# A change to a kernel

A Trainium2 kernel in Tile for eight cores. Each change is traced through the code before it is run; then its result is given, and at the end why.

## The inputs

From the reference program:

~~~python
kernel_name = 'mk_sandwich_d1_jaxref_r8_7b3f67'
_drawn_inputs = setup_float32
def setup_float32(seed: int=0):
    np.random.seed(seed)
    _w = jnp.asarray
    def _L0_attn_setup():
        import jax, jax.numpy as jnp
        import numpy as np
        B, S, D, H, HD = (2, 256, 128, 16, 64)
        key = jax.random.key(0)
        ks = jax.random.split(key, 5)
        sc = 1.0 / np.sqrt(D)
        return {'x': jax.random.normal(ks[0], (B, S, D), jnp.float32), 'Wq': jax.random.normal(ks[1], (D, H, HD), jnp.float32) * sc, 'bq': jnp.zeros((H, HD), jnp.float32), 'Wk': jax.random.normal(ks[2], (D, H, HD), jnp.float32) * sc, 'bk': jnp.zeros((H, HD), jnp.float32), 'Wv': jax.random.normal(ks[3], (D, H, HD), jnp.float32) * sc, 'bv': jnp.zeros((H, HD), jnp.float32), 'Wo': jax.random.normal(ks[4], (H, HD, D), jnp.float32) * (1.0 / np.sqrt(H * HD)), 'bo': jnp.zeros((D,), jnp.float32)}
    _L0_attn_in = _L0_attn_setup()
    def _L0_ffn_setup():
        import jax, jax.numpy as jnp
        import numpy as np
        D_MODEL, D_FF, RANK = (128, 512, 32)
        B, S = (4, 512)
        key = jax.random.key(0)
        ks = jax.random.split(key, 7)
        return {'x': jax.random.normal(ks[0], (B, S, D_MODEL), dtype=jnp.float32), 'U1': jax.random.normal(ks[1], (D_MODEL, RANK), dtype=jnp.float32) * 0.02, 'V1': jax.random.normal(ks[2], (RANK, D_FF), dtype=jnp.float32) * 0.02, 'b1': jnp.zeros((D_FF,), dtype=jnp.float32), 'U2': jax.random.normal(ks[3], (D_FF, RANK), dtype=jnp.float32) * 0.02, 'V2': jax.random.normal(ks[4], (RANK, D_MODEL), dtype=jnp.float32) * 0.02, 'b2': jnp.zeros((D_MODEL,), dtype=jnp.float32)}
    _L0_ffn_in = _L0_ffn_setup()
    _d = {'L0_attn_x': _L0_attn_in['x'], 'L0_attn_Wq': _L0_attn_in['Wq'], 'L0_attn_bq': _L0_attn_in['bq'], 'L0_attn_Wk': _L0_attn_in['Wk'], 'L0_attn_bk': _L0_attn_in['bk'], 'L0_attn_Wv': _L0_attn_in['Wv'], 'L0_attn_bv': _L0_attn_in['bv'], 'L0_attn_Wo': _L0_attn_in['Wo'], 'L0_attn_bo': _L0_attn_in['bo'], 'L0_ffn_U1': _L0_ffn_in['U1'], 'L0_ffn_V1': _L0_ffn_in['V1'], 'L0_ffn_b1': _L0_ffn_in['b1'], 'L0_ffn_U2': _L0_ffn_in['U2'], 'L0_ffn_V2': _L0_ffn_in['V2'], 'L0_ffn_b2': _L0_ffn_in['b2']}
    _x0 = _d['L0_attn_x']
    _d['L0_attn_x'] = jax.random.normal(jax.random.fold_in(jax.random.key(0), 1), (2, 2048, 128), dtype=_x0.dtype)
    del _x0
    return _d
def setup_float32(seed=0):
    import zlib
    import numpy as np
    out = dict(_drawn_inputs(seed))
    spreads = {'L0_attn_bq': (0.0, 0.269),
     'L0_attn_bk': (0.0, 0.8),
     'L0_attn_bv': (0.0, 0.1),
     'L0_attn_bo': (0.0, 0.1),
     'L0_ffn_b1': (0.0, 0.408),
     'L0_ffn_b2': (0.0, 0.1)}
    factors = {'L0_ffn_U1': 8.0, 'L0_ffn_V1': 8.0, 'L0_ffn_U2': 3.36, 'L0_ffn_V2': 2.795}
    for name, (base, spread) in spreads.items():
        noise = np.random.default_rng([zlib.crc32(name.encode()), seed]).standard_normal(out[name].shape)
        drawn = base * np.exp(spread * noise) if base else spread * noise
        out[name] = jnp.asarray(drawn.astype(out[name].dtype))
    for name, factor in factors.items():
        out[name] = (out[name] * factor).astype(out[name].dtype)
    return out
def setup_inputs():
    return {k: jnp.asarray(v).astype(jnp.bfloat16) for k, v in setup_float32(0).items()}
~~~

## The kernel

This version passes the check below.

~~~python
import concourse.bass as bass
import concourse.tile as tile
from concourse import mybir
from concourse.masks import make_identity
F32 = mybir.dt.float32
BF16 = mybir.dt.bfloat16
I32 = mybir.dt.int32
OP = mybir.AluOpType
AF = mybir.ActivationFunctionType
AX = mybir.AxisListType
EPS = 1e-5
NB, S, D, H, HD, FF = 2, 2048, 128, 16, 64, 512
QB = 512
NT = S // QB
KT = S // 128
NCH = NB * NT
NF = NCH // 2
def input_shard_spec():
    heads = ("core_a", "core_b", "hbm")
    return {
        "L0_attn_Wq": (None, heads, None),
        "L0_attn_Wk": (None, heads, None),
        "L0_attn_Wv": (None, heads, None),
        "L0_attn_bq": (heads, None),
        "L0_attn_bk": (heads, None),
        "L0_attn_bv": (heads, None),
    }
class Kernel:
    def __init__(self, tc, ins, out):
        self.tc, self.nc, self.ins, self.out = tc, tc.nc, ins, out
    def build(self):
        tc = self.tc
        with (
            tc.sbuf_pool(name="consts", bufs=1) as self.const,
            tc.sbuf_pool(name="acts", bufs=1) as self.acts,
            tc.sbuf_pool(name="work", bufs=2) as self.work,
            tc.sbuf_pool(name="small", bufs=3) as self.small,
            tc.sbuf_pool(name="pp", bufs=18) as self.pp,
            tc.sbuf_pool(name="tree", bufs=14) as self.tree,
            tc.psum_pool(name="ps_s", bufs=2) as self.ps_s,
            tc.psum_pool(name="ps_acc", bufs=1) as self.ps_acc,
            tc.psum_pool(name="ps_m", bufs=2) as self.ps_m,
        ):
            with tc.manual_schedule():
                self.attention()
    def load_x(self, eng, b, g):
        t = self.const.tile([128, 4, D], BF16, name=f"xg{b}_{g}")
        eng.dma_start(
            out=t[:], in_=self.ins["L0_attn_x"][b, g * QB : (g + 1) * QB, :].rearrange("(p n) d -> p n d", n=4)
        )
        self.xg[b, g] = t
    def load_first(self):
        nc, const, ins = self.nc, self.const, self.ins
        self.xg, self.w, self.bqk = {}, {}, {}
        def weight(eng, nm):
            wt = const.tile([128, 128], BF16, name=f"w{nm}")
            eng.dma_start(out=wt[:], in_=ins["L0_attn_W" + nm].rearrange("d h k -> d (h k)"))
            self.w[nm] = wt
        def bias(eng, nm):
            bt = const.tile([128, 1], BF16, name=f"b{nm}")
            eng.dma_start(out=bt[:], in_=ins["L0_attn_b" + nm].rearrange("h (k o) -> (h k) o", o=1))
            self.bqk[nm] = bt
        self.load_x(nc.sync, 0, 0)
        weight(nc.scalar, "k")
        weight(nc.scalar, "q")
        bias(nc.sync, "k")
        bias(nc.sync, "q")
        self.load_x(nc.scalar, 0, 1)
        self.rows = const.tile([1, 128 + 128 + 128 + 512], BF16, name="rows")
        self.bo = self.rows[:, 128:256]
        self.b2 = self.rows[:, 256:384]
        self.b1 = self.rows[:, 384:896]
        weight(nc.scalar, "v")
        self.bvb = const.tile([128, 128], BF16, name="bvb")
        nc.sync.dma_start(
            out=self.bvb[:], in_=ins["L0_attn_bv"].rearrange("(o h) k -> o (h k)", o=1).broadcast_to([128, 128])
        )
        self.load_x(nc.sync, 0, 2)
        self.load_x(nc.sync, 0, 3)
        for g in range(NT):
            self.load_x(nc.sync, 1, g)
    def first_consts(self):
        nc, const = self.nc, self.const
        self.ident = const.tile([128, 128], BF16, name="ident")
        make_identity(nc, self.ident[:])
        self.nhalf = const.tile([128, 16], F32, name="nhalf")
        nc.gpsimd.memset(self.nhalf[:], -0.5)
        self.ones = const.tile([1, 128], BF16, name="ones")
        nc.gpsimd.memset(self.ones[:], 1.0)
        self.onec = const.tile([128, 1], BF16, name="onec")
        nc.gpsimd.memset(self.onec[:], 1.0)
    def load_late(self):
        nc, const, ins = self.nc, self.const, self.ins
        q = nc.sync
        self.wo0 = const.tile([128, 8, D], BF16, name="wo0")
        q.dma_start(out=self.wo0[:], in_=ins["L0_attn_Wo"].rearrange("(r h) k m -> (h k) r m", h=2))
        q.dma_start(out=self.bo, in_=ins["L0_attn_bo"].rearrange("(o k) -> o k", o=1))
        q.dma_start(out=self.b2, in_=ins["L0_ffn_b2"].rearrange("(o k) -> o k", o=1))
        q.dma_start(out=self.b1, in_=ins["L0_ffn_b1"].rearrange("(o k) -> o k", o=1))
        self.b1c = const.tile([128, 4], BF16, name="b1c")
        q.dma_start(out=self.b1c[:], in_=ins["L0_ffn_b1"].rearrange("(f p) -> p f", p=128))
        self.u1 = const.tile([128, 32], BF16, name="u1")
        q.dma_start(out=self.u1[:], in_=ins["L0_ffn_U1"][:, :])
        self.v1 = const.tile([32, FF], BF16, name="v1")
        q.dma_start(out=self.v1[:], in_=ins["L0_ffn_V1"][:, :])
        self.u2 = const.tile([128, 4, 32], BF16, name="u2")
        q.dma_start(out=self.u2[:], in_=ins["L0_ffn_U2"].rearrange("(f p) r -> p f r", p=128))
        self.v20 = const.tile([32, D], BF16, name="v20")
        q.dma_start(out=self.v20[:], in_=ins["L0_ffn_V2"][:, :])
        pid = q.partition_id()
        xr = ins["L0_attn_x"].rearrange("b (t p s) d -> (b t) s p d", s=8, p=64)
        self.xo = const.tile([128, NF, D], BF16, name="xo")
        for ch in range(NCH):
            f, cc = divmod(ch, 2)
            q.dma_start(
                out=self.xo[cc * 64 : cc * 64 + 64, f, :],
                in_=xr[ch, bass.ds(pid, 1), :, :].rearrange("s p d -> (s p) d"),
            )
    UNIT = 0.93
    def grab(self):
        while self.held >= 2:
            yield
        self.held += 1
    def pe(self, cost, ready=0.0):
        while ready > self.now + 0.6 or (self.pe_left < cost and not self.pe_left == self.PE_ROOM):
            yield
        self.pe_left -= cost
        return self.now + 0.6 + (self.PE_ROOM - self.pe_left) + 0.2
    PE_ROOM = 0.45
    def dv(self, cost, ready=0.0):
        while ready > max(self.qv, self.now) + 0.15 or self.qv > self.now + 1.3:
            yield
        self.qv = max(self.qv, self.now, ready) + cost
        return self.qv + 0.1
    def po(self, cost, ready=0.0):
        while ready > max(self.qg, self.now) + 0.3 or self.qg > self.now + 2.5:
            yield
        self.qg = max(self.qg, self.now, ready) + cost
        return self.qg + 0.1
    def until(self, ready):
        while ready > self.now:
            yield
    def drop(self):
        self.held -= 1
    def mm_tile(self, shape, dtype, name):
        return self.ps_m.tile(shape, dtype, name=name, tag="m")
    def centred(self, src, shape, name):
        nc, const = self.nc, self.const
        dst = const.tile(shape, BF16, name=name)
        n = shape[1] if len(shape) == 3 else 1
        m = const.tile([shape[0], n, 1], F32, name=name + "m")
        s3 = src if len(shape) == 3 else src.unsqueeze(1)
        d3 = dst[:] if len(shape) == 3 else dst[:].unsqueeze(1)
        nc.vector.tensor_reduce(out=m[:, :, 0], in_=s3, op=OP.add, axis=AX.X)
        nc.vector.scalar_tensor_tensor(
            d3, m[:].broadcast_to([shape[0], n, D]), -1.0 / D, s3, OP.mult, OP.add
        )
        return dst
    def prep_weights(self):
        nc, const = self.nc, self.const
        yield from self.dv(2.5)
        self.wo = self.centred(self.wo0[:], [128, 8, D], "wo")
        yield
        yield from self.dv(1.8)
        self.v2 = self.centred(self.v20[:], [32, D], "v2")
        self.bo_c = self.centred(self.bo, [1, D], "boc")
        self.b2_c = self.centred(self.b2, [1, D], "b2c")
        yield from self.grab()
        t = yield from self.pe(0.4)
        ps = self.mm_tile([32, 5, 128], BF16, "pt")
        nc.tensor.transpose(ps[:, 0, :], self.u1[:], self.ident[:])
        for f in range(4):
            nc.tensor.transpose(ps[:, 1 + f, :], self.u2[:, f, :], self.ident[:])
        ut = const.tile([32, 5, 128], BF16, name="ut")
        t = yield from self.dv(0.65, t)
        nc.vector.tensor_copy(ut[:], ps[:])
        self.drop()
        yield from self.grab()
        t1 = yield from self.pe(0.3, t)
        self.w1 = const.tile([128, FF], BF16, name="w1")
        ps = self.mm_tile([128, FF], F32, "pw1")
        nc.tensor.matmul(ps[:], lhsT=ut[:, 0, :], rhs=self.v1[:], start=True, stop=True)
        yield from self.dv(0.65, t1)
        nc.vector.tensor_copy(self.w1[:], ps[:])
        self.drop()
        yield from self.grab()
        t = yield from self.pe(0.4, t)
        self.w2 = const.tile([128, 4, D], BF16, name="w2")
        ps = self.mm_tile([128, 4, D], F32, "pw2")
        for f in range(4):
            nc.tensor.matmul(ps[:, f, :], lhsT=ut[:, 1 + f, :], rhs=self.v2[:], start=True, stop=True)
        yield from self.dv(1.3, t)
        nc.vector.tensor_copy(self.w2[:], ps[:])
        self.w2h = const.tile([128, 4, D], BF16, name="w2h")
        nc.vector.tensor_scalar(self.w2h[:], ps[:], 0.5, None, OP.mult)
        self.drop()
    def norm_stats(self, srcs, parts, tag):
        nc, sm, v = self.nc, self.small, self.nc.vector
        n = len(srcs)
        st = sm.tile([128, n, 6], F32, name="st", tag="st" + tag)
        mv = sm.tile([128, n, 2], F32, name="mv", tag="mv" + tag)
        r = sm.tile([128, 2, n], F32, name="rs", tag="rs" + tag)
        for i, s in enumerate(srcs):
            v.bn_stats(st[:parts, i, :], s)
        for i in range(n):
            v.bn_aggr(mv[:parts, i, :], st[:parts, i, :])
        v.tensor_scalar(r[:parts, 0, :], mv[:parts, :, 1], EPS, None, OP.add)
        nc.gpsimd.tensor_tensor(r[:parts, 1, :], r[:parts, 0, :], self.nhalf[:parts, :n], OP.pow)
        return mv[:parts, :, 0], r[:parts, 1, :]
    def neg_shift(self, mean, r, tag):
        nb = self.small.tile([128, 4], F32, name="nb", tag="nb" + tag)
        n = mean.shape[-1]
        self.nc.vector.scalar_tensor_tensor(nb[:, :n], mean, -1.0, r, OP.mult, OP.mult)
        return nb
    def group_stats(self, b, g):
        xg = self.xg[b, g]
        self.st[b, g] = self.norm_stats([xg[:, n, :] for n in range(4)], 128, "x")
    def group_nb(self, b, g):
        self.nb[b, g] = self.neg_shift(*self.st[b, g], "x")
    def group_norm(self, b, g, eng):
        r, nb = self.st[b, g][1], self.nb[b, g]
        xn = self.work.tile([128, 4, D], BF16, name="xn", tag="xn", bufs=4)
        for n in range(4):
            eng.tensor_scalar(
                xn[:, n, :], self.xg[b, g][:, n, :], r[:, n : n + 1], nb[:, n : n + 1], OP.mult, OP.add
            )
        self.xn[b, g] = xn
    def group_T(self, b, g):
        ps = self.mm_tile([128, 4, 128], BF16, "pxT")
        for n in range(4):
            self.nc.tensor.transpose(ps[:, n, :], self.xn[b, g][:, n, :], self.ident[:])
        return ps
    def group_T_evac(self, b, g, ps):
        dst = self.xnT[b][:, g * QB : (g + 1) * QB].rearrange("d (p n) -> d n p", n=4)
        self.nc.vector.tensor_copy(dst, ps[:])
    def proj_qk(self, b, g, nm):
        ps = self.mm_tile([128, QB], F32, "pqk")
        self.nc.tensor.matmul(
            ps[:], lhsT=self.w[nm][:], rhs=self.xnT[b][:, g * QB : (g + 1) * QB], start=True, stop=True
        )
        return ps
    def proj_qk_evac(self, b, g, nm, ps, on_act=False):
        dst = (self.qT if nm == "q" else self.kT)[b, g]
        self.ready.add((nm, b, g))
        if on_act:
            self.nc.scalar.activation(dst[:], ps[:], AF.Identity, bias=self.bqk[nm][:], scale=1.0)
        else:
            self.nc.vector.tensor_scalar(dst[:], ps[:], self.bqk[nm][:], None, OP.add)
    def proj_v(self, b, g):
        nc = self.nc
        ps = self.mm_tile([128, 4, 128], F32, "pv")
        for n in range(4):
            k = g * 4 + n
            nc.tensor.matmul(
                ps[:, n, :], lhsT=self.xnT[b][:, k * 128 : (k + 1) * 128], rhs=self.w["v"][:], start=True, stop=True
            )
        return ps
    def proj_v_evac(self, b, g, ps):
        self.nc.vector.tensor_tensor(
            self.vv[b, g][:], ps[:], self.bvb[:].unsqueeze(1).broadcast_to([128, 4, 128]), OP.add
        )
        self.ready.add(("v", b, g))
    def group(self, b, g, q_too=True):
        t = 0.0
        if (b, g) not in self.st:
            t = yield from self.dv(1.35)
            self.group_stats(b, g)
            self.qg = max(self.qg, self.now, t) + 1.0
            t = self.qg + 0.1
        if (b, g) not in self.xn:
            t = yield from self.dv(0.1, t)
            self.group_nb(b, g)
            t = yield from self.po(1.7, t)
            self.group_norm(b, g, self.nc.gpsimd)
        yield from self.grab()
        t = yield from self.pe(0.35, t)
        ps = self.group_T(b, g)
        t = yield from self.dv(0.62, t)
        self.group_T_evac(b, g, ps)
        self.drop()
        yield from self.grab()
        tk = yield from self.pe(0.28, t)
        ps = self.proj_qk(b, g, "k")
        yield from self.dv(0.66, tk)
        self.proj_qk_evac(b, g, "k", ps)
        self.drop()
        yield from self.grab()
        tv = yield from self.pe(0.35, t)
        ps = self.proj_v(b, g)
        yield from self.dv(0.66, tv)
        self.proj_v_evac(b, g, ps)
        self.drop()
        if q_too:
            yield from self.group_q(b, g)
    def group_q(self, b, g):
        yield from self.grab()
        t = yield from self.pe(0.28)
        ps = self.proj_qk(b, g, "q")
        yield from self.dv(0.66, t)
        self.proj_qk_evac(b, g, "q", ps)
        self.drop()
    def qk_mm(self, s, ch, j, h, m):
        b, t = divmod(ch, NT)
        k = self.kT[b, j // 4]
        c0 = (j % 4) * 128 + 64 * m
        hs = slice(64 * h, 64 * h + 64)
        self.nc.tensor.matmul(
            s[64 * m : 64 * m + 64, h, :],
            lhsT=k[hs, c0 : c0 + 64],
            rhs=self.qT[b, t][hs, :],
            start=True,
            stop=True,
            tile_position=(64 * h, 64 * m),
        )
    def av_mm(self, acc, ch, j, p, h, m):
        v = self.vv[ch // NT, j // 4]
        ms = slice(64 * m, 64 * m + 64)
        hs = slice(64 * h, 64 * h + 64)
        self.nc.tensor.matmul(
            acc[m][hs, :],
            lhsT=v[ms, j % 4, hs],
            rhs=p[ms, h, :],
            start=(j == 0),
            stop=(j == KT - 1),
            tile_position=(64 * m, 64 * h),
        )
    def av(self, acc, ch, j, p):
        for h in range(2):
            for m in range(2):
                self.av_mm(acc, ch, j, p, h, m)
    def den_mm(self, den, leaves, k):
        t, h = divmod(k, 2)
        n = len(leaves)
        for i, lf in enumerate(leaves):
            self.nc.tensor.matmul(
                den[:, k : k + 1],
                lhsT=lf[:, h, t * 128 : t * 128 + 128],
                rhs=self.onec[:],
                start=i == 0,
                stop=i == n - 1,
            )
    def scale_rows(self, den):
        nc = self.nc
        rd = self.small.tile([128, 8], BF16, name="rd", tag="rd")
        with nc.allow_low_precision("softmax denominators feed a bf16 product"):
            nc.vector.reciprocal(rd[:], den[:])
        return rd
    def widen(self, rd):
        rx = self.small.tile([128, 8, 64], BF16, name="rx", tag="rx")
        self.nc.gpsimd.tensor_copy(rx[:], rd[:].unsqueeze(2).broadcast_to([128, 8, 64]))
        return rx
    def spread(self, rd):
        rb = self.mm_tile([128, 4, 128], F32, "rb")
        for t in range(4):
            self.nc.tensor.matmul(
                rb[:, t, :],
                lhsT=rd[:, 2 * t : 2 * t + 2, :].rearrange("p h c -> p (h c)"),
                rhs=self.ident[:],
                start=True,
                stop=True,
            )
        return rb
    def finish(self, ch, o, t_o):
        u0 = self.u
        while len(self.leaves[ch]) < 7:
            yield
        u1 = self.u
        yield from self.grab()
        den = self.mm_tile([128, 8], F32, "den")
        for t in range(4):
            for k in (2 * t, 2 * t + 1):
                e = yield from self.pe(0.22, self.leaf_at[ch])
                self.den_mm(den, self.leaves[ch], k)
        e = yield from self.dv(0.12, e)
        rd = self.scale_rows(den)
        self.drop()
        e = yield from self.po(0.5, e)
        rx = self.widen(rd)
        yield from self.grab()
        e = yield from self.pe(0.35, e)
        rb = self.spread(rx)
        e = yield from self.dv(0.65, max(e, t_o))
        ot = self.scaled(rb, o)
        self.drop()
        yield from self.po(0.1, e)
        self.exchange(ch, ot)
        print("FIN", ch, u0, u1, self.u, round(self.now, 1), round(self.qv, 1), round(self.qg, 1))
        if ch % 2 == 1:
            yield from self.ffn(ch // 2, e + 2.5)
    def exchange(self, ch, ot):
        f, cc = divmod(ch, 2)
        sem = self.cc.sems[ch]
        self.cc.remote_dma_broadcast_einops(
            self.recv[f][:, :, cc * 64 : cc * 64 + 64], ot[:], remote_sem=sem, rearrange="R q S c -> S q R c"
        )
        self.cc.wait_inc(sem, 16, acquire=[self.recv[f][:, :, cc * 64 : cc * 64 + 64]])
    def rows_stats(self, src, ready):
        t = yield from self.dv(0.55, ready)
        res = self.norm_stats([src], 128, "f")
        self.qg = max(self.qg, self.now, t) + 0.55
        return res, self.qg + 0.1
    def ffn(self, f, t):
        nc = self.nc
        v, g = nc.vector, nc.gpsimd
        n = 128
        recv = self.recv[f]
        yield from self.grab()
        t = yield from self.pe(0.45, t)
        y = self.mm_tile([n, D], F32, "y")
        nc.tensor.matmul(y[:], lhsT=self.ones[:, :n], rhs=self.bo_c[:], start=True, stop=False)
        for c in range(8):
            nc.tensor.matmul(y[:], lhsT=recv[:, c, :], rhs=self.wo[:, c, :], start=False, stop=(c == 7))
            if c == 3:
                t = yield from self.pe(0.3)
        (_, rs), t = yield from self.rows_stats(y[:], t)
        x1 = self.work.tile([128, D], F32, name="x1", tag="x1")
        t = yield from self.dv(0.27, t)
        v.scalar_tensor_tensor(x1[:], y[:], rs, self.xo[:, f, :], OP.mult, OP.add)
        self.drop()
        (mean, rs), t = yield from self.rows_stats(x1[:], t)
        xn = self.work.tile([128, D], BF16, name="xn2", tag="xn2")
        t = yield from self.dv(0.27, t)
        v.tensor_scalar(xn[:], x1[:], mean, rs, OP.subtract, OP.mult)
        yield from self.grab()
        t = yield from self.pe(0.1, t)
        pt = self.mm_tile([128, n], BF16, "pt2")
        nc.tensor.transpose(pt[:], xn[:], self.ident[:])
        xnT = self.work.tile([128, n], BF16, name="xn2T", tag="xn2T")
        t = yield from self.dv(0.15, t)
        v.tensor_copy(xnT[:], pt[:])
        self.drop()
        yield from self.grab()
        u = self.mm_tile([128, 4, n], F32, "u")
        for k in range(4):
            t1 = yield from self.pe(0.18, t)
            nc.tensor.matmul(u[:, k, :], lhsT=self.w1[:, k * 128 : k * 128 + 128], rhs=xnT[:], start=True, stop=True)
        uh = self.work.tile([128, 4, n], F32, name="uh", tag="uh")
        t = yield from self.dv(0.62, t1)
        v.tensor_tensor(uh[:], u[:], self.b1c[:].unsqueeze(2).broadcast_to([128, 4, n]), OP.add)
        self.drop()
        t = yield from self.po(3.4, t)
        z = self.work.tile([128, 4, n], F32, name="z", tag="z")
        c = 0.7978845608028654
        g.tensor_tensor(z[:], uh[:], uh[:], OP.mult)
        g.tensor_scalar(z[:], z[:], 0.044715 * c, c, OP.mult, OP.add)
        g.tensor_tensor(z[:], z[:], uh[:], OP.mult)
        yield from self.until(t)
        nc.scalar.activation(z[:], z[:], AF.Tanh)
        self.now += 0.52
        gl = self.work.tile([128, 4, n], BF16, name="gl", tag="gl")
        t = yield from self.dv(0.62, self.now + 0.1)
        v.scalar_tensor_tensor(gl[:], z[:], 1.0, uh[:], OP.add, OP.mult)
        yield from self.grab()
        t = yield from self.pe(0.35, t)
        fp = self.mm_tile([n, D], F32, "fp")
        nc.tensor.matmul(fp[:], lhsT=self.ones[:, :n], rhs=self.b2_c[:], start=True, stop=False)
        for k in range(4):
            nc.tensor.matmul(fp[:], lhsT=gl[:, k, :], rhs=self.w2h[:, k, :], start=False, stop=(k == 3))
        (_, rs), t = yield from self.rows_stats(fp[:], t)
        fin = self.work.tile([128, D], BF16, name="fin", tag="fin")
        t = yield from self.dv(0.27, t)
        v.scalar_tensor_tensor(fin[:], fp[:], rs, x1[:], OP.mult, OP.add)
        self.drop()
        yield from self.po(0.1, t)
        self.gather(f, fin)
        print("FFN", f, self.u)
        yield from self.until(t + 3)
        self.store(f, (nc.sync, nc.sync))
    def gather(self, f, fin):
        sem = self.cc.sems[NCH + f]
        self.cc.remote_dma_broadcast_einops(self.every[f][:], fin[:], remote_sem=sem, repeat="R p f -> S p R f")
        self.cc.wait_inc(sem, 16, acquire=[self.every[f][:]])
    def store(self, f, engs):
        for i, eng in enumerate(engs):
            b, t = divmod(2 * f + i, NT)
            eng.dma_start(
                out=self.out[b, t * QB : (t + 1) * QB, :].rearrange("(p s) d -> p s d", s=8),
                in_=self.every[f][i * 64 : i * 64 + 64],
            )
    def scaled(self, rb, o):
        ot = self.work.tile([128, 8, 64], BF16, name="ot", tag="ot")
        self.nc.vector.tensor_tensor(
            ot[:].rearrange("p s c -> p c s"),
            rb[:].rearrange("p t (c s) -> p (t c) s", s=8),
            o[:].rearrange("p (c s) -> p c s", s=8),
            OP.mult,
        )
        return ot
    def heat(self, n):
        for _ in range(n):
            self.nc.tensor.matmul(self.hot, lhsT=self.warm[:, 0:128], rhs=self.warm[:], start=True, stop=True)
    def tail_den(self, leaves, first=False, last=False):
        for i, lf in enumerate(leaves):
            for k in range(8):
                t, h = divmod(k, 2)
                self.nc.tensor.matmul(
                    self.tden[:, k : k + 1],
                    lhsT=lf[:, h, t * 128 : t * 128 + 128],
                    rhs=self.onec[:],
                    start=first and i == 0 and k == 0,
                    stop=last and i == len(leaves) - 1 and k == 7,
                )
    def tail(self, acc):
        nc = self.nc
        v, g, te = nc.vector, nc.gpsimd, nc.tensor
        f, n = NF - 1, 128
        s0 = self.ps_s.tile([128, 2, QB], F32, name="s", tag="s")
        s1 = self.ps_s.tile([128, 2, QB], F32, name="s", tag="s")
        y, u = s0[:, 0, 0:128], s0[:, 1, :].rearrange("p (k n) -> p k n", k=4)
        fp, self.hot = s1[:, 0, 0:128], s1[:, 1, :]
        a0 = self.work.tile([128, QB], F32, name="a0", tag="a0")
        nc.scalar.activation(a0[:], acc[0][:], AF.Copy)
        rd = self.small.tile([128, 8], BF16, name="rd", tag="rd")
        with nc.allow_low_precision("softmax denominators feed a bf16 product"):
            v.reciprocal(rd[:], self.tden[:])
        o = self.work.tile([128, QB], F32, name="o", tag="o")
        v.tensor_tensor(o[:], acc[1][:], a0[:], OP.add)
        rx = self.small.tile([128, 8, 64], BF16, name="rx", tag="rx")
        nc.scalar.activation(rx[:], rd[:].unsqueeze(2).broadcast_to([128, 8, 64]), AF.Copy)
        nc.scalar.preload_act_table(AF.Gelu_apprx_tanh)
        te.matmul(y, lhsT=self.ones[:, :n], rhs=self.bo_c[:], start=True, stop=False)
        te.matmul(fp, lhsT=self.ones[:, :n], rhs=self.b2_c[:], start=True, stop=False)
        for k in range(4):
            te.matmul(
                u[:, k, :], lhsT=self.b1[:, k * 128 : k * 128 + 128], rhs=self.ones[:, :n], start=(k == 0), stop=False
            )
        rb = self.spread(rx)
        ot = self.scaled(rb, o)
        self.exchange(NCH - 1, ot)
        self.heat(6)
        recv = self.recv[f]
        for c in range(8):
            te.matmul(y, lhsT=recv[:, c, :], rhs=self.wo[:, c, :], start=False, stop=(c == 7))
        self.heat(4)
        _, rs = self.norm_stats([y], n, "f")
        x1 = self.work.tile([128, D], F32, name="x1", tag="x1")
        v.scalar_tensor_tensor(x1[:], y, rs, self.xo[:, f, :], OP.mult, OP.add)
        mean, rs = self.norm_stats([x1[:]], n, "f")
        xn = self.work.tile([128, D], BF16, name="xn2", tag="xn2")
        v.tensor_scalar(xn[:], x1[:], mean, rs, OP.subtract, OP.mult)
        pt = self.mm_tile([128, n], BF16, "pt2")
        te.transpose(pt[:], xn[:], self.ident[:])
        xnT = self.work.tile([128, n], BF16, name="xn2T", tag="xn2T")
        v.tensor_copy(xnT[:], pt[:])
        for k in range(4):
            te.matmul(
                u[:, k, :], lhsT=self.w1[:, k * 128 : k * 128 + 128], rhs=xnT[:], start=False, stop=(k == 3)
            )
        gl = self.work.tile([128, 4, n], BF16, name="gl", tag="gl")
        nc.scalar.activation(gl[:], u, AF.Gelu_apprx_tanh)
        for k in range(4):
            te.matmul(fp, lhsT=gl[:, k, :], rhs=self.w2[:, k, :], start=False, stop=(k == 3))
        _, rs = self.norm_stats([fp], n, "f")
        fin = self.work.tile([128, D], BF16, name="fin", tag="fin")
        v.scalar_tensor_tensor(fin[:], fp, rs, x1[:], OP.mult, OP.add)
        self.gather(f, fin)
        self.store(f, (nc.sync, nc.scalar))
    def attention(self):
        nc, tc, a = self.nc, self.tc, self.acts
        self.nb, self.st, self.xn, self.xnT, self.qT, self.kT, self.vv = {}, {}, {}, {}, {}, {}, {}
        for b in range(NB):
            self.xnT[b] = a.tile([128, S], BF16, name=f"xnT{b}")
            for g in range(NT):
                self.qT[b, g] = a.tile([128, QB], BF16, name=f"qT{b}_{g}")
                self.kT[b, g] = a.tile([128, QB], BF16, name=f"kT{b}_{g}")
                self.vv[b, g] = a.tile([128, 4, 128], BF16, name=f"v{b}_{g}")
        self.recv = [a.tile([128, 8, 128], BF16, name=f"recv{f}") for f in range(NF)]
        self.every = [a.tile([128, 8, D], BF16, name=f"every{f}") for f in range(NF)]
        self.held, self.now, self.qv, self.qg, self.pe_left = 0, 0.0, 0.0, 0.0, 0.0
        self.ready = set()
        self.load_first()
        self.first_consts()
        shared = [t[:] for t in self.recv + self.every]
        with tc.collective(replica_groups=[list(range(8))], shared_outs=shared, sems=NCH + NF) as self.cc:
            self.main_loop()
    def main_loop(self):
        nc = self.nc
        units = [(ch, j) for ch in range(NCH) for j in range(KT)]
        NU = len(units)
        self.leaves = {ch: [] for ch in range(NCH)}
        self.leaf_at = {}
        self.late = []
        warm = self.warm = self.const.tile([128, QB], BF16, name="warm")
        nc.vector.memset(warm[:], 0.0)
        wps = self.mm_tile([128, QB], F32, "warmps")
        for _ in range(10):
            nc.tensor.matmul(wps[:], lhsT=warm[:, 0:128], rhs=warm[:], start=True, stop=True)
        self.group_stats(0, 0)
        self.group_stats(0, 1)
        self.group_nb(0, 0)
        self.group_norm(0, 0, nc.vector)
        self.group_nb(0, 1)
        self.group_norm(0, 1, nc.gpsimd)
        ps = self.group_T(0, 0)
        self.group_T_evac(0, 0, ps)
        pk = self.proj_qk(0, 0, "k")
        pq = self.proj_qk(0, 0, "q")
        self.proj_qk_evac(0, 0, "k", pk)
        self.proj_qk_evac(0, 0, "q", pq, on_act=True)
        ss = {}
        for u in range(2):
            ss[u] = self.ps_s.tile([128, 2, QB], F32, name="s", tag="s")
            for h in range(2):
                for m in range(2):
                    self.qk_mm(ss[u], *units[u], h, m)
        pv = self.proj_v(0, 0)
        self.group_stats(0, 2)
        self.proj_v_evac(0, 0, pv)
        self.load_late()
        tasks = []
        starts = {}
        def at(u, gen):
            starts.setdefault(u, []).append(gen)
        at(0, self.group(0, 1, False))
        at(0, self.group(0, 2, False))
        at(2, self.group(0, 3, False))
        at(11, self.group_q(0, 1))
        at(20, self.group_q(0, 2))
        at(22, self.group_q(0, 3))
        at(28, self.prep_weights())
        for g in range(4):
            at(34 + 5 * g, self.group(1, g))
        l1q, l2q = [], []
        nodes1 = {}
        def leaf(ch, t, ready):
            self.leaves[ch].append(t)
            self.leaf_at[ch] = max(self.leaf_at.get(ch, 0), ready)
        def tree_add(ch, i, p0, p1):
            t = self.tree.tile([128, 2, QB], BF16, name="t1", tag="t1")
            nc.vector.tensor_tensor(t[:], p0[:], p1[:], OP.add)
            self.qv = max(self.qv, self.now) + 0.61
            if i == 0:
                nodes1[ch] = t
            elif i == 1:
                l2q.append((self.qv + 0.1, ch, nodes1.pop(ch), t))
            else:
                leaf(ch, t, self.qv + 0.1)
        def tree_step(force=False):
            while l1q and (self.qv < self.now + 0.8 or len(l1q) > 3 or force):
                tree_add(*l1q.pop(0))
            while l2q and ((l2q[0][0] < max(self.qg, self.now) and self.qg < self.now + 2.5) or force):
                r, ch, t0, t1 = l2q.pop(0)
                t = self.tree.tile([128, 2, QB], BF16, name="t2", tag="t2")
                nc.gpsimd.tensor_tensor(t[:], t0[:], t1[:], OP.add)
                self.qg = max(self.qg, self.now, r) + 2.1
                leaf(ch, t, self.qg + 0.1)
        acc, prev, todo = None, None, []
        for u, (ch, j) in enumerate(units):
            self.u = u
            self.now += self.UNIT
            self.pe_left = self.PE_ROOM
            tasks += starts.pop(u, [])
            self.step(tasks)
            need = [("v", ch // NT, j // 4)]
            if u + 2 < NU:
                c2, j2 = units[u + 2]
                need += [("k", c2 // NT, j2 // 4), ("q", c2 // NT, c2 % NT)]
            while not self.ready.issuperset(need):
                self.late.append((u, [x for x in need if x not in self.ready]))
                self.now += 0.2
                self.pe_left = self.PE_ROOM
                self.step(tasks)
            if j == 0:
                last_acc = acc
                acc = [self.ps_acc.tile([128, QB], F32, name=f"acc{m}") for m in range(2)]
            p = self.pp.tile([128, 2, QB], BF16, name="p", tag="p")
            nc.scalar.activation(p[:], ss.pop(u)[:], AF.Exp, scale=0.125)
            nxt = None
            if u + 2 < NU:
                nxt = ss[u + 2] = self.ps_s.tile([128, 2, QB], F32, name="s", tag="s")
                for h in range(2):
                    for m in range(2):
                        self.qk_mm(nxt, *units[u + 2], h, m)
            if u == NU - 1:
                self.av(*todo.pop(0))
                tree_step(True)
                print("LATE", self.late, "left", len(tasks))
                while tasks:
                    self.now += self.UNIT
                    self.pe_left = self.PE_ROOM
                    self.step(tasks)
                self.tden = self.mm_tile([128, 8], F32, "den")
                self.tail_den(self.leaves[ch] + [prev], first=True)
            todo.append((acc, ch, j, p))
            while len(todo) > (u < NU - 1):
                self.av(*todo.pop(0))
            if ch == NCH - 1 and j >= 14:
                pass
            elif j % 2 == 1:
                (l2q if j // 2 in (2, 5) else l1q).append(
                    (self.now + self.UNIT + 0.1, ch, prev, p) if j // 2 in (2, 5) else (ch, j // 2, prev, p)
                )
            prev = p
            if j == 0 and ch > 0:
                acc0 = last_acc
                a0 = self.work.tile([128, QB], F32, name="a0", tag="a0")
                nc.vector.tensor_copy(a0[:], acc0[0][:])
                o = self.work.tile([128, QB], F32, name="o", tag="o")
                nc.vector.tensor_tensor(o[:], acc0[1][:], a0[:], OP.add)
                self.qv = max(self.qv, self.now + self.UNIT + 0.6) + 1.25
                tasks.append(self.finish(ch - 1, o, self.qv + 0.1))
            tree_step()
        self.tail_den([p], last=True)
        self.tail(acc)
    def step(self, tasks):
        for gen in list(tasks):
            try:
                next(gen)
            except StopIteration:
                tasks.remove(gen)
def kernel(tc, ins, outs):
    Kernel(tc, ins, outs[0]).build()
~~~

## The check

Each version is built for the chip and then run in the instruction-level simulator with its race detector on. The run must end, and the outputs must be finite and agree with the reference within bounds. A version can fail by a data race, a semaphore race, a deadlock, NaN or inf, wrong values, a read of memory that it has not written, or a refusal by the build. The simulator fills memory that was never written with NaN and refuses most reads of bytes that still belong to an earlier tile. Tile gives a tile its slot at its first write; tiles of one tag take their slots in the order in which the code first writes them, while other ready work may be reordered; a deadlock over slots is found when the kernel is built.

## Change 1, to the kernel above

~~~diff
--- before.py
+++ after.py
@@ -122,11 +122,14 @@
             yield
         self.held += 1
     def pe(self, cost, ready=0.0):
-        while ready > self.now + 0.6 or (self.pe_left < cost and not self.pe_left == self.PE_ROOM):
+        while ready > self.now + 0.6 or self.pe_used + cost > self.pe_room:
             yield
-        self.pe_left -= cost
-        return self.now + 0.6 + (self.PE_ROOM - self.pe_left) + 0.2
-    PE_ROOM = 0.45
+        self.pe_used += cost
+        return self.now + 0.8 + self.pe_used
+    def tick(self, n=1.0):
+        self.now += n * self.UNIT
+        self.turn = not self.turn
+        self.pe_used, self.pe_room = 0.0, 0.58 if self.turn else 0.0
     def dv(self, cost, ready=0.0):
         while ready > max(self.qv, self.now) + 0.15 or self.qv > self.now + 1.3:
             yield
@@ -166,7 +169,7 @@
         self.bo_c = self.centred(self.bo, [1, D], "boc")
         self.b2_c = self.centred(self.b2, [1, D], "b2c")
         yield from self.grab()
-        t = yield from self.pe(0.4)
+        t = yield from self.pe(0.28)
         ps = self.mm_tile([32, 5, 128], BF16, "pt")
         nc.tensor.transpose(ps[:, 0, :], self.u1[:], self.ident[:])
         for f in range(4):
@@ -176,7 +179,7 @@
         nc.vector.tensor_copy(ut[:], ps[:])
         self.drop()
         yield from self.grab()
-        t1 = yield from self.pe(0.3, t)
+        t1 = yield from self.pe(0.28, t)
         self.w1 = const.tile([128, FF], BF16, name="w1")
         ps = self.mm_tile([128, FF], F32, "pw1")
         nc.tensor.matmul(ps[:], lhsT=ut[:, 0, :], rhs=self.v1[:], start=True, stop=True)
@@ -184,7 +187,7 @@
         nc.vector.tensor_copy(self.w1[:], ps[:])
         self.drop()
         yield from self.grab()
-        t = yield from self.pe(0.4, t)
+        t = yield from self.pe(0.28, t)
         self.w2 = const.tile([128, 4, D], BF16, name="w2")
         ps = self.mm_tile([128, 4, D], F32, "pw2")
         for f in range(4):
@@ -273,7 +276,7 @@
             t = yield from self.po(1.7, t)
             self.group_norm(b, g, self.nc.gpsimd)
         yield from self.grab()
-        t = yield from self.pe(0.35, t)
+        t = yield from self.pe(0.28, t)
         ps = self.group_T(b, g)
         t = yield from self.dv(0.62, t)
         self.group_T_evac(b, g, ps)
@@ -285,7 +288,7 @@
         self.proj_qk_evac(b, g, "k", ps)
         self.drop()
         yield from self.grab()
-        tv = yield from self.pe(0.35, t)
+        tv = yield from self.pe(0.28, t)
         ps = self.proj_v(b, g)
         yield from self.dv(0.66, tv)
         self.proj_v_evac(b, g, ps)
@@ -351,6 +354,9 @@
         return rx
     def spread(self, rd):
         rb = self.mm_tile([128, 4, 128], F32, "rb")
+        self.spread_to(rb, rd)
+        return rb
+    def spread_to(self, rb, rd):
         for t in range(4):
             self.nc.tensor.matmul(
                 rb[:, t, :],
@@ -359,7 +365,6 @@
                 start=True,
                 stop=True,
             )
-        return rb
     def finish(self, ch, o, t_o):
         u0 = self.u
         while len(self.leaves[ch]) < 7:
@@ -369,7 +374,7 @@
         den = self.mm_tile([128, 8], F32, "den")
         for t in range(4):
             for k in (2 * t, 2 * t + 1):
-                e = yield from self.pe(0.22, self.leaf_at[ch])
+                e = yield from self.pe(0.19, self.leaf_at[ch])
                 self.den_mm(den, self.leaves[ch], k)
         e = yield from self.dv(0.12, e)
         rd = self.scale_rows(den)
@@ -377,7 +382,7 @@
         e = yield from self.po(0.5, e)
         rx = self.widen(rd)
         yield from self.grab()
-        e = yield from self.pe(0.35, e)
+        e = yield from self.pe(0.28, e)
         rb = self.spread(rx)
         e = yield from self.dv(0.65, max(e, t_o))
         ot = self.scaled(rb, o)
@@ -405,7 +410,7 @@
         n = 128
         recv = self.recv[f]
         yield from self.grab()
-        t = yield from self.pe(0.45, t)
+        t = yield from self.pe(0.4, t)
         y = self.mm_tile([n, D], F32, "y")
         nc.tensor.matmul(y[:], lhsT=self.ones[:, :n], rhs=self.bo_c[:], start=True, stop=False)
         for c in range(8):
@@ -432,7 +437,7 @@
         yield from self.grab()
         u = self.mm_tile([128, 4, n], F32, "u")
         for k in range(4):
-            t1 = yield from self.pe(0.18, t)
+            t1 = yield from self.pe(0.08, t)
             nc.tensor.matmul(u[:, k, :], lhsT=self.w1[:, k * 128 : k * 128 + 128], rhs=xnT[:], start=True, stop=True)
         uh = self.work.tile([128, 4, n], F32, name="uh", tag="uh")
         t = yield from self.dv(0.62, t1)
@@ -451,7 +456,7 @@
         t = yield from self.dv(0.62, self.now + 0.1)
         v.scalar_tensor_tensor(gl[:], z[:], 1.0, uh[:], OP.add, OP.mult)
         yield from self.grab()
-        t = yield from self.pe(0.35, t)
+        t = yield from self.pe(0.28, t)
         fp = self.mm_tile([n, D], F32, "fp")
         nc.tensor.matmul(fp[:], lhsT=self.ones[:, :n], rhs=self.b2_c[:], start=True, stop=False)
         for k in range(4):
@@ -481,7 +486,7 @@
         ot = self.work.tile([128, 8, 64], BF16, name="ot", tag="ot")
         self.nc.vector.tensor_tensor(
             ot[:].rearrange("p s c -> p c s"),
-            rb[:].rearrange("p t (c s) -> p (t c) s", s=8),
+            rb[:, :, :].rearrange("p t (c s) -> p (t c) s", s=8),
             o[:].rearrange("p (c s) -> p c s", s=8),
             OP.mult,
         )
@@ -500,34 +505,37 @@
                     start=first and i == 0 and k == 0,
                     stop=last and i == len(leaves) - 1 and k == 7,
                 )
-    def tail(self, acc):
+    def tail(self, acc, tasks):
         nc = self.nc
         v, g, te = nc.vector, nc.gpsimd, nc.tensor
         f, n = NF - 1, 128
-        s0 = self.ps_s.tile([128, 2, QB], F32, name="s", tag="s")
+        s0 = self.s0
         s1 = self.ps_s.tile([128, 2, QB], F32, name="s", tag="s")
         y, u = s0[:, 0, 0:128], s0[:, 1, :].rearrange("p (k n) -> p k n", k=4)
-        fp, self.hot = s1[:, 0, 0:128], s1[:, 1, :]
+        fp, rb, self.hot = y, s1[:, 0, :].rearrange("p (t c) -> p t c", t=4), s1[:, 1, :]
         a0 = self.work.tile([128, QB], F32, name="a0", tag="a0")
         nc.scalar.activation(a0[:], acc[0][:], AF.Copy)
         rd = self.small.tile([128, 8], BF16, name="rd", tag="rd")
         with nc.allow_low_precision("softmax denominators feed a bf16 product"):
-            v.reciprocal(rd[:], self.tden[:])
+            v.reciprocal(rd[:], self.tden)
         o = self.work.tile([128, QB], F32, name="o", tag="o")
         v.tensor_tensor(o[:], acc[1][:], a0[:], OP.add)
         rx = self.small.tile([128, 8, 64], BF16, name="rx", tag="rx")
         nc.scalar.activation(rx[:], rd[:].unsqueeze(2).broadcast_to([128, 8, 64]), AF.Copy)
         nc.scalar.preload_act_table(AF.Gelu_apprx_tanh)
         te.matmul(y, lhsT=self.ones[:, :n], rhs=self.bo_c[:], start=True, stop=False)
-        te.matmul(fp, lhsT=self.ones[:, :n], rhs=self.b2_c[:], start=True, stop=False)
         for k in range(4):
             te.matmul(
                 u[:, k, :], lhsT=self.b1[:, k * 128 : k * 128 + 128], rhs=self.ones[:, :n], start=(k == 0), stop=False
             )
-        rb = self.spread(rx)
+        self.spread_to(rb, rx)
         ot = self.scaled(rb, o)
         self.exchange(NCH - 1, ot)
-        self.heat(6)
+        while tasks:
+            self.tick()
+            self.pe_room = 1.0
+            self.step(tasks)
+        self.heat(3)
         recv = self.recv[f]
         for c in range(8):
             te.matmul(y, lhsT=recv[:, c, :], rhs=self.wo[:, c, :], start=False, stop=(c == 7))
@@ -546,6 +554,7 @@
             te.matmul(
                 u[:, k, :], lhsT=self.w1[:, k * 128 : k * 128 + 128], rhs=xnT[:], start=False, stop=(k == 3)
             )
+        te.matmul(fp, lhsT=self.ones[:, :n], rhs=self.b2_c[:], start=True, stop=False)
         gl = self.work.tile([128, 4, n], BF16, name="gl", tag="gl")
         nc.scalar.activation(gl[:], u, AF.Gelu_apprx_tanh)
         for k in range(4):
@@ -566,7 +575,8 @@
                 self.vv[b, g] = a.tile([128, 4, 128], BF16, name=f"v{b}_{g}")
         self.recv = [a.tile([128, 8, 128], BF16, name=f"recv{f}") for f in range(NF)]
         self.every = [a.tile([128, 8, D], BF16, name=f"every{f}") for f in range(NF)]
-        self.held, self.now, self.qv, self.qg, self.pe_left = 0, 0.0, 0.0, 0.0, 0.0
+        self.held, self.now, self.qv, self.qg = 0, 0.0, 0.0, 0.0
+        self.pe_used, self.pe_room, self.turn = 0.0, 0.0, False
         self.ready = set()
         self.load_first()
         self.first_consts()
@@ -647,8 +657,7 @@
         acc, prev, todo = None, None, []
         for u, (ch, j) in enumerate(units):
             self.u = u
-            self.now += self.UNIT
-            self.pe_left = self.PE_ROOM
+            self.tick()
             tasks += starts.pop(u, [])
             self.step(tasks)
             need = [("v", ch // NT, j // 4)]
@@ -657,8 +666,8 @@
                 need += [("k", c2 // NT, j2 // 4), ("q", c2 // NT, c2 % NT)]
             while not self.ready.issuperset(need):
                 self.late.append((u, [x for x in need if x not in self.ready]))
-                self.now += 0.2
-                self.pe_left = self.PE_ROOM
+                self.tick(0.2)
+                self.pe_room = 0.58
                 self.step(tasks)
             if j == 0:
                 last_acc = acc
@@ -675,11 +684,8 @@
                 self.av(*todo.pop(0))
                 tree_step(True)
                 print("LATE", self.late, "left", len(tasks))
-                while tasks:
-                    self.now += self.UNIT
-                    self.pe_left = self.PE_ROOM
-                    self.step(tasks)
-                self.tden = self.mm_tile([128, 8], F32, "den")
+                self.s0 = self.ps_s.tile([128, 2, QB], F32, name="s", tag="s")
+                self.tden = self.s0[:, 0, 0:8]
                 self.tail_den(self.leaves[ch] + [prev], first=True)
             todo.append((acc, ch, j, p))
             while len(todo) > (u < NU - 1):
@@ -701,7 +707,7 @@
                 tasks.append(self.finish(ch - 1, o, self.qv + 0.1))
             tree_step()
         self.tail_den([p], last=True)
-        self.tail(acc)
+        self.tail(acc, tasks)
     def step(self, tasks):
         for gen in list(tasks):
             try:
~~~

### Trace

1. The hunks, in order.
 - `pe` and new `tick`: Python pacing fields `pe_used`, `pe_room`, `turn`. `pe_left` and `PE_ROOM` go.
 - `prep_weights`, `group`, `finish`, `ffn`: new costs passed to `pe`, moving the issue points of ps_m tiles (tag "m", 2 banks).
 - `spread` splits into `spread` and `spread_to(rb, rd)`.
 - `scaled`: `rb[:]` becomes `rb[:, :, :]`.
 - `tail`: takes `tasks`; s0 comes from `self.s0`; `fp` becomes `y`; `rb` moves to s1 bank 0; the fp bias matmul moves later; the task drain moves here; `heat(6)` becomes `heat(3)`.
 - `attention`: initial fields. Main loop: `tick` calls; the drain before the tail is removed; `tden` becomes `self.s0[:, 0, 0:8]`.

2. Names. Is any use of `pe_left` or `PE_ROOM` left? The uses were in `pe`, `attention`, the unit loop, the late loop and the old drain; each is replaced. `turn`, `pe_used` and `pe_room` are set in `attention` before `main_loop`. `self.s0` is set at u = NU-1 = 127, before `tail` reads it.

3. Can a generator wait for ever? `pe` needs `pe_used + cost <= pe_room`. Room is 0.58 on alternate ticks, and the largest cost is 0.4. In `ffn`, 0.4 then 0.3 makes 0.7, so the second half of the y group waits for the next open turn. In `finish`, 0.19 × 3 = 0.57 fits, so eight columns take three turns. In the late loop, `tick(0.2)` resets use and room is then set to 0.58; `now` rises on each trip, so ready times are passed. In the tail loop room is 1.0. No grab is nested inside another, so `held` always falls again. Every wait ends.

4. Does slower PE pacing break a slot order? Capacity is now 0.58 per two units, about 4.64 per 16-unit channel. The densest stretch is units 28 to 64: prep 0.84, four groups 4.48, two finishes 3.6, one ffn 1.4, about 10.3 against 10.4. Some work may slip. Which tiles forbid slipping?
 - "o" has 2 slots: o of channel ch, written at unit 16(ch+1), needs `finish(ch-2)` past `scaled`, which was started 32 units earlier. For finish(1), started at 32 behind only prep and any leftovers, three den turns and one spread turn end well before 64. finish(2) has from 48 to 80.
 - "t1" has 14 slots at 6 per channel, so a leaf may outlive its channel by more than one whole channel. "t2" has 14 at 3 per channel.
 - "xn" has 4: the four b=0 tiles are consumed before the b=1 groups that start at unit 34, and those four need no reuse among themselves.
 - Keys and queries: the late loop holds the unit until `ready` contains them, and each group starts before its first need (group(1,3) at 49; its k is needed at u = 74).
 None is crossed by this count.

5. ps_m: a den tile is now open across about six units while another task may take and drop the other bank. Could the new tile be tied to the den's slot? `held` allows two live tiles for two slots, and slots come from free ones at first write, so a third tile finds the slot that was dropped. An open y group stays in its own bank across a yield, so no other start clears its written bits.

6. Does `prep_weights` finish setting `wo`, `bo_c`, `w1` and `w2h` before `ffn(0)` names them? Prep starts at 28 and stands earlier in `tasks`. ffn(0) comes only after finish(1), started at 32, has passed den, reciprocal, widen, spread and scale. `y` wants only `wo` and `bo_c`, made in the first two DVE stages. `w1` and `w2h` come two and three PE stages in, while ffn reaches them after two statistics rounds.

7. PSUM in the tail. Tag "s" has two slots of two banks. Unit u uses slot u % 2: tile 126 slot 0, tile 127 slot 1. `s0` is first written by `tail_den(..., first=True)` at u = 127, after the exp that reads tile 126 in code; it gets slot 0. The exp of tile 127 is also issued before it. `s1` is first written by `spread_to` and gets slot 1. No later "s" tile is made.

8. tden lies in s0 bank 0, columns 0 to 7. First matmul: start at i = 0, k = 0, over 128 output partitions, so the whole bank's bits clear, as the Trainium skill's PSUM page states; k = 1..7 overwrite on clear bits, later leaves add. Does anything start in that bank before `tail_den([p], last=True)`? Between them stand only av matmuls into acc and no task drain. Six leaves, then p14, then p15 make up the sum, as the forced `tree_step(True)` delivers the six: one from pairs 0 and 1, and pairs 2 to 6.

9. y covers tden's bytes. `v.reciprocal(rd[:], self.tden)` precedes the y bias matmul in code, so Tile orders the write after the read. y's start then clears bank 0; `u` is in bank 1, where k = 0 starts and k = 1..3 overwrite.

10. fp is y. Readers of y are `norm_stats([y])` and the x1 instruction, both before `te.matmul(fp, ..., start=True)`. x1 is in SBUF, and `fin` reads that x1 plus fp. The start clears only bank 0, while `gl` reads bank 1. Four matmuls follow one start, so the bias is neither lost nor doubled.

11. rb as an AP: shape [128, 4, 128] over 512 columns. `rb[:, t, :]` is one 512-byte run; in `scaled`, strides t = 128 and c = 8 with 16 c per t merge to 64 steps of 8. Only one DVE operand is PSUM (o and ot are SBUF). `hot` is s1 bank 1, so heat does not touch rb's bank while DVE reads it.

12. Tasks drained after `exchange(7)`. If finish(6) is still pending, its exchange writes recv[3] columns 0:64 on sem 6, the tail's writes 64:128 on sem 7. The recv reads for y come after the loop, so both `wait_inc` acquisitions precede them in code. Slots: tail's `o` needs o(5), consumed long before; o(6) stays in the other slot. `ot`, `rd` and `rx` have a free slot each in code order. A pending ffn(2) uses ps_m banks, not s0 or s1. Its Tanh, if still pending, would follow the Gelu preload; the ScalarE page states the back end puts a load before each activation needing one, so the tail's Gelu is covered. All cores issue the same order, sends before waits.

13. Weighing. No added operand is new to its engine, and arithmetic is unchanged. The riskiest access is the y/fp/tden sharing of s0 bank 0, closed by `v.reciprocal` and the x1 instruction standing before each start. The remaining doubt is slot order under the slower PE pacing, which the count in step 4 leaves with room. A pass is the forecast.

Verdict before the run: it passes the check (chance of passing: 85 in 100).

### Result

The version deadlocked.

~~~text
concourse.bass_interp.DeadlockException: Deadlock detected!
Tile o_1536 (needed by I-1537, InstTensorTensor from kernel.py::705) is waiting for a slot of tag 'o' (without tag= or offset=, a tile's tag is its name) of pool 'work' (bufs=2); all of that tag's slots are held by o_1239, o_897.
Tile acc1_1522 (needed by I-1546, InstMatmult from kernel.py::322) is waiting for a slot of tag 'acc1' (without tag= or offset=, a tile's tag is its name) of pool 'ps_acc' (bufs=1); all of that tag's slots are held by acc1_1225.
If the tiles on a line above must be live at the same time, raise bufs= for their tag or give some of them another tag.
Core 0, ins I-1547, InstMatmult from kernel.py::322 deadlocked waiting for instruction I-1546, InstMatmult from kernel.py::322 to start in instruction I-1547
Core 0, ins I-1548, InstMatmult from kernel.py::322 deadlocked waiting for instruction I-1547, InstMatmult from kernel.py::322 to start in instruction I-1548
Core 0, ins I-1549, InstTensorScalarPtr from kernel.py::251 deadlocked waiting for instruction I-1537, InstTensorTensor from kernel.py::705 to start in instruction I-1549
Core 0, ins I-1550, InstMatmult from kernel.py::338 deadlocked waiting for instruction I-1548, InstMatmult from kernel.py::322 to start in instruction I-1550
Core 0, ins I-1551, InstMatmult from kernel.py::338 deadlocked waiting for instruction I-1550, InstMatmult from kernel.py::338 to start in instruction I-1551
Core 0, ins I-1552, InstMatmult from kernel.py::338 deadlocked waiting for instruction I-1551, InstMatmult from kernel.py::338 to start in instruction I-1552
Core 0, ins I-1555, InstMatmult from kernel.py::338 deadlocked waiting for instruction I-1554, InstMatmult from /op
~~~

## Trying a fix

Pool 'work' has two "o" slots. The third o, o_1536, is written before the use that frees o_897; acc1_1522 waits because that o write must read acc1_1225. Tile o(ch-1) is written at u = 16·ch, so `finish(ch-3)` must already have issued `scaled`. By the instruction numbers these are likely o(1), o(2) and o(3), at u = 64. Step 4 counts PE cost only, but `finish` also needs `grab`, twice. `group` and `prep_weights` call `drop` and `grab` in one resume, so two of them can keep `held` at 2 while `finish` waits. Change 1's `tick`, closing every second turn, stretches each stage. Den matmuls (line 338) still follow the o write. Nothing enforces the slot order, whatever the costs; `need` can. The tail's o(7) needs finish(5) likewise, since its drain was moved.

~~~diff
--- before.py
+++ after.py
@@ -390,4 +390,5 @@
         yield from self.po(0.1, e)
         self.exchange(ch, ot)
+        self.ready.add(("o", ch))
         print("FIN", ch, u0, u1, self.u, round(self.now, 1), round(self.qv, 1), round(self.qg, 1))
         if ch % 2 == 1:
@@ -662,4 +663,8 @@
             self.step(tasks)
             need = [("v", ch // NT, j // 4)]
+            if j == 0 and ch >= 3:
+                need.append(("o", ch - 3))
+            if u == NU - 1:
+                need.append(("o", ch - 2))
             if u + 2 < NU:
                 c2, j2 = units[u + 2]
~~~

Every third o is now written only after `scaled` and `exchange` of the o it replaces, so its slot is free in code order, in the tail too. The late loop ends if seven leaves exist; 32 units after that channel's end they should. At most 14 "t1" tiles of three channels then precede the fourth channel's first. The tail's moved drain and shared banks have not yet been run and are the main remaining risk. Chance of passing: 83 in 100.

The patched version passed the check.

The run confirms that the third "o" write needed the earlier `finish` issued first; it does not show which tasks held the places, and no run was made on a chip. The patch cures the fault for the check. Where a `finish` is late it issues pending tasks ahead of the unit's own work, and waiting for `exchange` asks slightly more than the "o" slot needs. The link of the tokens to the instruction numbers is a guess, and the guard at `u == NU - 1` was not tested alone.

The "t1" count given with the patch is false. Each channel before the last writes six "t1" tiles, so three such channels write 18. `tree_step` leaves at most three pairs waiting, so at least 15 of the 18 are written before the next channel's first unit. The 17th reuses an earlier tile's slot and may be written before the new token is asked for. The patch therefore does not force the release of a "t1" slot before that write; only the pacing does, and in this run it sufficed.

## Why change 1 failed

The message shows the rule: a third tile of a two-slot tag gets a slot only if the last use of a held tile can run without waiting for the third tile's write. Under `manual_schedule` the Vector queue keeps code order, so a freeing `scaled` that comes later in code cannot pass the waiting add. Before the change only pacing protected these lines: `pe` had room in every unit, and each `finish` happened to reach `scaled` in time.

On a chip. The build stops while the instructions are being ordered, so no program exists and nothing reaches a chip.

The trace in hindsight. Step 4 named the right tag and the right condition, then closed it with "one spread turn end well before 64". It added PE costs to 10.3 against 10.4 and took that near balance to clear every tag. A finish also needs two places from `grab`, `dv` and `po` windows, and its turn in the task list; none was traced. "Behind only prep and any leftovers" was not safe for the places: groups started at 34 to 49 can take them too, though they stand later in the list. Hand-running the pacing generators from the first unit would have shown whether an `o` was still unread when the second `o` after it was written. Asking what in the code forces that order would have shown that nothing does; the patched version puts it into `need`.

Step 3's "Every wait ends" shows progress, not progress before a deadline, and its "eight columns take three turns" holds only where no other task has used those turns. Step 5 treated den's longer hold as a slot question and missed its delay to others. Step 4's "o" line also gives finish(2) no arithmetic. Its capacity sum takes all of each turn's 0.58 as usable, but after the 0.4 of an ffn only 0.18 is left, in which neither a 0.28 nor a 0.19 fits. Step 12's "consumed long before", said of o(5), rests on pacing too; no line forced it once the drain had moved behind the tail's `o`. Step 13's "room" rests on the same sum.

To carry over. When a change alters the pacing of tasks that release a two-slot tile, look for a line that forces the release before each write that reuses a slot, wherever the release stands in the same queue or waits for that write; where there is none, run the schedule by hand, grabs and polling order included. A capacity total that nearly balances settles nothing.
